# A change to a kernel

A Trainium2 kernel in raw Bass for eight cores. Each change is traced through the code before it is run; then its result is given, and at the end why.

## The inputs

From the reference program:

~~~python
kernel_name = 'mk_perceiver_d2_seqx_r8_d35dc0'
~~~

The reference program's inputs, by name, type and shape, before any split over the cores:

~~~text
x: float32 [4, 128, 128]
ctx_1024: float32 [4, 2048, 128]
mask_BxS2_bf1: bool [4, 2048]
L0_xattn_ln_x_g: float32 [128]
L0_xattn_ln_x_b: float32 [128]
L0_xattn_ln_l_g: float32 [128]
L0_xattn_ln_l_b: float32 [128]
L0_xattn_qn_g: float32 [64]
L0_xattn_kn_g: float32 [64]
L0_xattn_Wq: float32 [128, 1024]
L0_xattn_Wkv: float32 [128, 2048]
L0_xattn_Wout: float32 [1024, 128]
L0_xattn_bout: float32 [128]
L0_attn_Wq: float32 [128, 1024]
L0_attn_bq: float32 [1024]
L0_attn_Wk: float32 [128, 1024]
L0_attn_bk: float32 [1024]
L0_attn_Wv: float32 [128, 1024]
L0_attn_bv: float32 [1024]
L0_attn_Wo: float32 [1024, 128]
L0_attn_bo: float32 [128]
L0_attn_W1: float32 [128, 512]
L0_attn_b1: float32 [512]
L0_attn_W2: float32 [512, 128]
L0_attn_b2: float32 [128]
L0_attn_g1: float32 [128]
L0_attn_be1: float32 [128]
L0_attn_g2: float32 [128]
L0_attn_be2: float32 [128]
L0_ffn_Wqkv: float32 [6, 128, 3072]
L0_ffn_q_scale: float32 [6, 64]
L0_ffn_k_scale: float32 [6, 64]
L0_ffn_Wo: float32 [6, 1024, 128]
L0_ffn_ln_g: float32 [6, 128]
L0_ffn_ln_b: float32 [6, 128]
L0_ffn_W1: float32 [6, 128, 682]
L0_ffn_b1: float32 [6, 682]
L0_ffn_W2: float32 [6, 341, 128]
L0_ffn_b2: float32 [6, 128]
L1_xattn_Wq_c: float32 [128, 128]
L1_xattn_bq_c: float32 [128]
L1_xattn_Wk_s: float32 [128, 128]
L1_xattn_bk_s: float32 [128]
L1_xattn_Wv_s: float32 [128, 128]
L1_xattn_bv_s: float32 [128]
L1_xattn_Wq_s: float32 [128, 128]
L1_xattn_bq_s: float32 [128]
L1_xattn_Wk_c: float32 [128, 128]
L1_xattn_bk_c: float32 [128]
L1_xattn_Wv_c: float32 [128, 128]
L1_xattn_bv_c: float32 [128]
L1_xattn_Wg: float32 [128, 256]
L1_xattn_bg: float32 [128]
L1_attn_Wq: float32 [128, 128]
L1_attn_Wk: float32 [128, 128]
L1_attn_Wv: float32 [128, 128]
L1_attn_Wc: float32 [128, 128]
L1_attn_Ltri: float32 [16, 8, 8]
L1_ffn_router_w: float32 [8, 128]
L1_ffn_router_bias: float32 [8]
L1_ffn_sw1: float32 [128, 256]
L1_ffn_sw3: float32 [128, 256]
L1_ffn_sw2: float32 [256, 128]
L1_ffn_ew1: float32 [8, 128, 128]
L1_ffn_ew2: float32 [8, 128, 128]
~~~

## The kernel

This version passes the check below. Parts that the changes do not touch are left out, as marked.

~~~python
from contextlib import ExitStack
import concourse.bass as bass
import numpy as np
from concourse import mybir
from concourse.alu_op_type import AluOpType as ALU
F32 = mybir.dt.float32
BF16 = mybir.dt.bfloat16
F16 = mybir.dt.float16
U8 = mybir.dt.uint8
U32 = mybir.dt.uint32
ACT = mybir.ActivationFunctionType
AX = mybir.AxisListType
P = 128
# ... lines 14 to 16 left out
N = B * P
D = 128
H = 16
DH = 64
INNER = H * DH
PAIRS = INNER // P
CTX = 2048
CT = CTX // P
# ... lines 25 to 28 left out
        self.eng, self.sem, self.done = eng, sem, 0
    def link(self, ins):
        ins.then_inc(self.sem, 1)
        self.done += 1
        self.eng.wait_ge(self.sem, self.done)
# ... lines 34 to 46 left out
    def sb(self, name, shape, dt=F32):
        return self.ctx.enter_context(self.nc.sbuf_tensor(f"{self.name}_{name}", shape, dt))
    def ps(self, name, shape, dt=F32):
        return self.ctx.enter_context(self.nc.psum_tensor(f"{self.name}_{name}", shape, dt))
    def sem(self, name):
        return self.nc.alloc_semaphore(f"{self.name}_{name}")
class Norm:
# ... lines 54 to 58 left out
    def vector(self, eng, own, src, dst, count, part=None):
        nc = self.nc
        first, end = part or (0, self.tiles)
        for t in range(first, end):
            last = nc.vector.bn_stats(self.stat[:, t, :], src[:, t, :])
        own.link(last)
        for t in range(first, end):
            last = nc.vector.bn_aggr(self.mv[:, t, :], self.stat[:, t, :])
        own.link(last)
        nc.vector.tensor_scalar(self.var[:, first:end], self.mv[:, first:end, 1], 1e-5, None, ALU.add).then_inc(self.var_ready, 1)
        eng.wait_ge(self.rstd_ready, count)
        for t in range(first, end):
            last = nc.vector.tensor_scalar(dst[:, t, :], src[:, t, :], self.mv[:, t, 0:1], self.rstd[:, t:t + 1],
                                           ALU.subtract, ALU.mult)
        return last
    def pool(self, eng, count, part=None):
        first, end = part or (0, self.tiles)
        eng.wait_ge(self.var_ready, count)
        self.nc.gpsimd.tensor_tensor(self.rstd[:, first:end], self.var[:, first:end], self.mhalf[:, 0:end - first], ALU.pow).then_inc(self.rstd_ready, 1)
# ... lines 78 to 94 left out
class TransformerWeights:
    FF = int(D * 4 * 2 / 3)
    FT = (FF + P - 1) // P
    LOADS, CONSTANTS = 8, 3
    def __init__(self, s):
# ... lines 100 to 102 left out
        self.tables, self.band, self.shift = s.sb("lt_tables", [P, 4, DH]), s.sb("lt_band", [P, P]), s.sb("lt_shift", [P, P])
# ... lines 104 to 107 left out
    def load_constants(self, sp, io):
        sp.dma_start(self.tables[:].rearrange("p a n -> p (a n)"), io["rotary"]).then_inc(self.const_in, 16)
        sp.dma_start(self.band[:], io["band"]).then_inc(self.const_in, 16)
        sp.dma_start(self.shift[:], io["shift"]).then_inc(self.const_in, 16)
# ... lines 112 to 131 left out
        self.before = s.sb("ca_before", [P, P])
# ... lines 133 to 160 left out
class ContextSide:
    def __init__(self, s):
        self.raw = s.sb("ctx_raw", [P, CT, D])
        self.k_T, self.q_T = s.sb("ctx_k_T", [P, CTX]), s.sb("ctx_q_T", [P, 2, P])
# ... lines 165 to 172 left out
def latent_cross_attention(nc, io, g):
    KT = CT + 1
    KEYS = KT * P
    NT = KT + 1
    LAG = 3
# ... lines 178 to 183 stand in the diff
    EARLY = 2
    GROUPS = [range(a, min(a + 4, KT)) for a in range(0, KT, 4)]
    NG = len(GROUPS)
# ... lines 187 to 192 stand in the diff
        w_kv = s.sb("w_kv", [P, 2 * INNER])
        w_out = s.sb("w_out", [P, PAIRS, D])
        cols = s.sb("cols", [P, 8])
# ... lines 196 to 206 left out
        xn_T = s.sb("xn_T", [P, KEYS])
        maskb = s.sb("maskb", [P, CTX], U8)
        pen = s.sb("pen", [P, KEYS])
        ss, root, inv, rn = (s.sb(n, [P, 2, H]) for n in ("ss", "root", "inv", "rn"))
        err = s.sb("err", [P, H])
        keys = s.sb("keys", [P, KT, PAIRS, P])
        queries = s.sb("queries", [P, PAIRS, P])
        keys_b = keys[:].bitcast(BF16).rearrange("p t c (k a) -> p t c k a", a=2)
        queries_b = queries[:].bitcast(BF16).rearrange("p c (k a) -> p c k a", a=2)
# ... lines 216 to 219 left out
        p_T = s.sb("p_T", [P, RING, 2, 2, BANK], F16)
        unused = w_q[:].bitcast(BF16)[:, 0:2 * BANK].rearrange("p (e n) -> p e n", e=2)
        sq = prob[:].rearrange("p r e n -> p (r e n)")[:, 0:2 * INNER].rearrange("p (a n) -> p a n", a=2)
# ... lines 223 to 230 stand in the diff
        x_halves = s.sb("x_halves", [P, KT, 2, D + 2], F16)
        flat_xn = xn_T[:]
        att_T = flat_xn[:, 0:INNER].rearrange("p (c q) -> p c q", q=P)
        bound, over = s.sb("bound", [P, 2, D + 1]), s.sb("over", [P, D])
        bounds = keys[:, 0, :, :].rearrange("p c k -> p (c k)")[:, 0:4 * (D + 1)].rearrange("p (a d) -> p a d", a=4)
# ... lines 236 to 238 left out
        bank = s.ps("bank", [P, 8, BANK])
# ... lines 240 to 246 left out
        pen_ready = s.sem("pen_ready")
        proj_ready, sq_ready, ss_ready, root_ready, inv_ready, rn_ready, kn_ready = (s.sem(n) for n in
            ("proj_ready", "sq_ready", "ss_ready", "root_ready", "inv_ready", "rn_ready", "kn_ready"))
# ... lines 250 to 257 stand in the diff
            ("summed", "rsum_ready", "o_even", "o_odd", "o_turned", "oT_ready", "v_ready", "att_ready"))
        latn_ready, latT_turned, latT_ready = s.sem("latn_ready"), s.sem("latT_turned"), s.sem("latT_ready")
        y_ready, x_ready = s.sem("y_ready"), s.sem("x_ready")
        mask_dram = io["mask_BxS2_bf1"]
        x_res, ident = g["x_res"], g["ident"]
        block = ctx.enter_context(nc.Block())
        def rough_banks(p, c):
            first = 2 * (c % 3) if p == 0 else 4
            return first, first + 1
        def sim_banks(u):
            return 2 * (u % 2), 2 * (u % 2) + 1
        def half(e):
            return slice(e * DH, (e + 1) * DH)
        def masked_until(p, c):
            return 2 * (p * NG + c + 1)
# ... lines 273 to 277 left out
        def _(sp):
            for c in range(4):
                tiles = slice(4 * c, 4 * c + 4)
                sp.dma_start(ctx_raw[:, tiles, :], context(slice(0, 1))[:, tiles, :]).then_inc(ctx_in[c], 16)
            sp.dma_start(w_q[:], io["L0_xattn_Wq"]).then_inc(w_q_in, 16)
            sp.dma_start(w_kv[:, 0:INNER], io["L0_xattn_Wkv"][:, 0:INNER]).then_inc(w_k_in, 16)
            for j, n in enumerate(("qn_g", "kn_g")):
                gain_in = io["L0_xattn_" + n]
                for half in range(2):
                    sp.dma_start(cols[half * DH:(half + 1) * DH, 5 + j:6 + j], gain_in.rearrange("(p a) -> p a", a=1)).then_inc(gains_in, 16)
                sp.dma_start(gain_rows[:, j, :], row(gain_in)).then_inc(gains_in, 16)
            sp.dma_start(maskb[:], mask(slice(0, 1))).then_inc(mask_in, 16)
            sp.dma_start(w_kv[:, INNER:], io["L0_xattn_Wkv"][:, INNER:]).then_inc(w_in, 16)
# ... lines 291 to 297 stand in the diff
        AFFINE_LOADS = 8
        @block.gpsimd
        def _(pool):
# ... lines 301 to 305 left out
                nc.gpsimd.tensor_tensor(xn[:, t, :], xn[:, t, :], own_rows[:, 1, :], ALU.add).then_inc(xn_ready, 1)
            nc.gpsimd.memset(pen[:, CTX:KEYS], 0.0)
            latent = slice(CT, CT + 1)
# ... lines 309 to 317 stand in the diff
                        k = (t - 1) % 2
                        pool.wait_ge(inv_ready, t)
                        own.link(nc.gpsimd.tensor_tensor(err[:], inv[:, k, :], inv[:, k, :], ALU.mult))
# ... lines 321 to 326 stand in the diff
                    if 2 <= t < CT + 2:
                        affine_tokens(t - 2)
                nc.gpsimd.tensor_tensor(xn[:, CT, :], lat[:, 0, :], over[:], ALU.mult).then_inc(xn_ready, 1)
# ... lines 330 to 333 left out
                for u in range(UNITS):
                    n = len(GROUPS[u % NG]) * P
# ... lines 336 to 339 left out
        def _(pe):
            def project(b, t):
                if t >= LAG:
                    pe.wait_ge(kn_ready, b * NT + (t - LAG + 1))
# ... lines 344 to 350 left out
                keys = xn_T[:, tile * P:(tile + 1) * P]
                for c in range(2):
                    w = w_q[:, c * BANK:(c + 1) * BANK] if t == 0 else w_kv[:, c * BANK:(c + 1) * BANK]
                    mm = nc.tensor.matmul(bank[:, 2 * (t % LAG) + c, :], keys, w, start=True, stop=True)
                mm.then_inc(proj_ready, 1)
            def turn(b, t):
                pe.wait_ge(kn_ready, b * NT + (t + 1))
                if t == 0:
                    pe.wait_ge(xnT_ready, 5)
                for half in range(2):
                    if t >= 1:
                        pe.wait_ge(kept, 2 * t - 1 + half)
                    for c in range(PAIRS // 2):
                        k = half * (PAIRS // 2) + c
                        mm = nc.tensor.transpose(bank[:, 6 + half, c * P:(c + 1) * P], kn[:, t % 2, k * P:(k + 1) * P], ident[:])
                    mm.then_inc(kn_turned, 1)
            def rough_score(p, c):
                tiles, n = slice(GROUPS[c][0], GROUPS[c][-1] + 1), len(GROUPS[c]) * P
                if p == 0:
                    pe.wait_ge(kept, 2 * (GROUPS[c][-1] + 2))
                    if c < 3:
                        pe.wait_ge(kn_ready, NT - LAG + 1 + c)
                    else:
                        pe.wait_ge(masked, masked_until(0, c - 3))
# ... lines 375 to 381 stand in the diff
                    mm = nc.tensor.matmul(bank[:, rough_banks(p, c)[e], 0:n].rearrange("p (t k) -> p t k", k=P), queries_b[half(e), p, :, 1],
                                          keys_b[half(e), tiles, p, :, 1], start=True, stop=True)
                mm.then_inc(rough_ready, 1)
            def turn_shift(p):
                pe.wait_ge(shift_ready, p + 1)
                nc.tensor.transpose(bank[:, 4, 0:P], shift[:], ident[:]).then_inc(shift_turned, 1)
# ... lines 388 to 407 stand in the diff
                if c >= 2:
                    pe.wait_ge(xnT_ready, c)
                for j in range(4):
                    mm = nc.tensor.transpose(bank[:, 6 + c % 2, j * P:(j + 1) * P], z[:, 4 * c + j, :], ident[:])
                mm.then_inc(zT_ready, 1)
            def gather(u):
                p, c = u // NG, u % NG
# ... lines 415 to 428 left out
            def turn_gathered(p):
                pe.wait_ge(o_even, p + 1)
                pe.wait_ge(o_odd, p + 1)
                if p + 2 < PAIRS:
                    pe.wait_ge(masked, masked_until(p + 2, NG - 1))
# ... lines 434 to 436 left out
            def value(p):
                pe.wait_ge(oT_ready, p + 1)
                for e in range(2):
                    h = 2 * p + e
                    mm = nc.tensor.matmul(bank[half(e), 5, 2 * P:3 * P], w_kv[:, INNER + h * DH:INNER + (h + 1) * DH], o_T[:, e, :],
                                          start=True, stop=True)
                mm.then_inc(v_ready, 1)
            def put_out(pairs):
                pe.wait_ge(att_ready, pairs[-1] + 1)
                for c in pairs:
# ... lines 447 to 455 stand in the diff
                mm = nc.tensor.transpose(bank[:, 5, t * P:(t + 1) * P], lat_n[:, t, :], ident[:])
            mm.then_inc(latT_turned, 1)
            def batch(b):
                for t in range(EARLY, NT + LAG):
                    if t < NT:
# ... lines 461 to 471 stand in the diff
                    p, c = u // NG, u % NG
                    maxima = MAXIMA_AT.get(c, ()) if p + 1 < PAIRS else ()
                    score(p, c)
                    if maxima:
                        rough_score(p + 1, maxima[0])
# ... lines 477 to 484 left out
                    if len(maxima) > 1:
                        rough_score(p + 1, maxima[1])
# ... lines 487 to 492 left out
            for c in range(4):
                turn_context(c)
                stay_warm(WARM[c + 1])
# ... lines 496 to 499 left out
        def _(act):
# ... lines 501 to 506 left out
            def square(b, t):
                act.wait_ge(proj_ready, b * NT + (t + 1))
                if t >= 2:
                    act.wait_ge(ss_ready, b * NT + (t - 1))
                src = bank[:, 2 * (t % LAG):2 * (t % LAG) + 2, :].rearrange("p a n -> p (a n)")
                nc.scalar.activation(sq[:, t % 2, :], src, ACT.Square, scale=DH ** -0.5).then_inc(sq_ready, 1)
            def square_root(b, t):
                act.wait_ge(ss_ready, b * NT + (t + 1))
                nc.scalar.activation(root[:, t % 2, :], ss[:, t % 2, :], ACT.Sqrt).then_inc(root_ready, 1)
            def keep_turned(b, t):
                for h in range(2):
                    act.wait_ge(kn_turned, 2 * t + 1 + h)
                    four = slice(4 * h, 4 * h + 4)
                    if t == 0:
                        act.wait_ge(gain_ready, 1)
                        nc.scalar.activation(queries[:, four, :].rearrange("p c k -> p (c k)"), bank[:, 6 + h, :], ACT.Copy,
                                             scale=cols[:, 4:5]).then_inc(kept, 1)
                    else:
# ... lines 525 to 531 stand in the diff
                act.wait_ge(sim_ready, u + 1)
                if u >= RING:
                    act.wait_ge(low_even, u - RING + 1)
                    act.wait_ge(low_odd, u - RING + 1)
                nc.scalar.activation(prob[:, u % RING, :, 0:n], bank[:, first:first + 2, 0:n], ACT.Exp, bias=exp_bias, scale=unit).then_inc(exp_ready, 1)
            def keep_prob(u):
                n = len(GROUPS[u % NG]) * P
# ... lines 539 to 541 left out
                nc.scalar.copy(p_T[:, u % RING, 0, :, 0:n], prob[:, u % RING, :, 0:n]).then_inc(p_high, 1)
# ... lines 543 to 554 left out
            nc.scalar.copy(xn_T[:, CTX:KEYS], lat_T[:, 0, :]).then_inc(xnT_ready, 1)
# ... lines 556 to 559 left out
            def batch(b):
                for t in range(NT + LAG):
                    if t < NT:
                        square(b, t)
                    if 1 <= t <= NT:
                        square_root(b, t - 1)
                    if t == NT:
                        preload(ACT.Exp)
                    if t >= LAG:
                        keep_turned(b, t - LAG)
# ... lines 570 to 579 stand in the diff
                    exponent(u)
                    keep_prob(u)
                    if c == BEHIND - 1 and p > 0:
# ... lines 583 to 593 left out
        def _(dve):
            own = Chain(dve, dve_own)
            def statistics(src, tiles, at=0):
                for t in tiles:
                    last = nc.vector.bn_stats(stat[:, at + t, :], src[:, t, :])
                own.link(last)
                for t in tiles:
                    last = nc.vector.bn_aggr(mv[:, at + t, :], stat[:, at + t, :])
                own.link(last)
                every = slice(at + tiles[0], at + tiles[-1] + 1)
                nc.vector.tensor_scalar(ve[:, every], mv[:, every, 1], 1e-5, None, ALU.add).then_inc(var_ready, 1)
            def standardise(src, dst, tiles, rstd_count, signal=None, at=0):
                dve.wait_ge(rstd_ready, rstd_count)
                for t in tiles:
                    last = nc.vector.tensor_scalar(dst[:, t, :], src[:, t, :], mv[:, at + t, 0:1], rstd[:, at + t:at + t + 1],
                                                   ALU.subtract, ALU.mult)
                    if signal:
                        last.then_inc(signal, 1)
                return last
# ... lines 613 to 620 stand in the diff
            def normalise(b, t):
                dve.wait_ge(rn_ready, b * NT + (t + 1))
                if t >= 2:
                    dve.wait_ge(kn_turned, 2 * (t - 1))
                src = bank[:, 2 * (t % LAG):2 * (t % LAG) + 2, :].rearrange("p a (h e) -> p (a h) e", e=DH)
                nc.vector.tensor_tensor(kn[:, t % 2, :].rearrange("p (h e) -> p h e", e=DH), src,
                                        rn[:, t % 2, :].unsqueeze(2).to_broadcast([P, H, DH]), ALU.mult).then_inc(kn_ready, 1)
            def weigh_gains():
                dve.wait_ge(gains_in, 16 * GAIN_LOADS)
                own.link(nc.vector.tensor_tensor(gain_rows[:, 0, :], gain_rows[:, 0, :], gain_rows[:, 1, :], ALU.mult))
                nc.vector.tensor_reduce(gain[:, 2:3], gain_rows[:, 0, :], AX.X, ALU.max)
                own.link(nc.vector.tensor_reduce(gain[:, 3:4], gain_rows[:, 0, :], AX.X, ALU.min, negate=True))
# ... lines 633 to 640 left out
            def mask_part(p, c):
                lo, n = c * BANK, len(GROUPS[c]) * P
                dve.wait_ge(rough_ready, p * NG + c + 1)
                for e in range(2):
                    if p + c > 0:
                        dve.wait_ge(masked, masked_until(p, c) - 3 + e)
                    nc.vector.tensor_tensor_reduce(out=unused[:, e, 0:n], in0=bank[:, rough_banks(p, c)[e], 0:n], in1=pen[:, lo:lo + n], scale=1.0,
                                                   scalar=-3e38, op0=ALU.add, op1=ALU.max, accum_out=mx[:, e, c:c + 1]).then_inc(masked, 1)
            def row_max(p):
                dve.wait_ge(masked, masked_until(p, NG - 1))
                if p == 0:
# ... lines 652 to 658 stand in the diff
                nc.vector.tensor_tensor(p_T[:, u % RING, 1, 0, 0:n], prob[:, u % RING, 0, 0:n], p_T[:, u % RING, 0, 0, 0:n],
                                        ALU.subtract).then_inc(low_even, 1)
            def normalise_gathered(p):
                dve.wait_ge(summed, NG * (p + 1))
# ... lines 663 to 670 left out
            def affine():
                dve.wait_ge(affine_in, 16 * AFFINE_LOADS)
                own.link(nc.vector.tensor_tensor(lat[:], lat_n[:], rows[:, 2:3, :].to_broadcast([P, B, D]), ALU.mult))
                nc.vector.tensor_tensor(lat[:], lat[:], rows[:, 3:4, :].to_broadcast([P, B, D]), ALU.add)
            def bound_tokens():
# ... lines 676 to 681 left out
                nc.vector.tensor_tensor(own_rows[:], rows[:, 0:2, :], over[:].unsqueeze(1).to_broadcast([P, 2, D]), ALU.mult).then_inc(over_ready, 1)
# ... lines 683 to 687 left out
            def attention(b):
                for t in range(NT + LAG):
                    if 2 <= t <= NT + 1:
                        normalise(b, t - 2)
                    if 1 <= t <= NT:
                        invert(b, t - 1)
                    if t == 2:
                        dve.wait_ge(mask_in, 16)
                        nc.vector.tensor_scalar(pen[:, 0:CTX].rearrange("a (t p) -> a t p", p=P), maskb[:].rearrange("a (p t) -> a t p", p=P),
# ... lines 697 to 704 stand in the diff
                    p, c = u // NG, u % NG
                    if c == 0 and p > 1:
                        attend(p - 2)
                    if p + 1 < PAIRS:
                        for k in MAXIMA_AT.get(c, ()):
                            mask_part(p + 1, k)
# ... lines 711 to 723 left out
            statistics(x_res, range(B), at=CT)
            measure(0)
            own.link(standardise(x_res, lat, range(B), 1, at=CT))
            statistics(lat, range(B), at=CT)
            measure(1)
            standardise(lat, lat_n, range(B), 3, at=CT).then_inc(latn_ready, 1)
# ... lines 730 to 740 left out
def linear_attention(nc, io, g):
# ... lines 742 to 744 left out
    PH = PAIRS // HALVES
    GROUPS = [range(0, 3), range(3, 6), range(6, PAIRS)]
    K_BANK, V_BANK, Q_BANK, SUM_BANK, MEET_BANK, TURN_BANK = 0, 2, 4, 0, 3, 6
    WARM = (8, 4, 4)
    WO_BANK, XT_BANK, F_BANK, Y_BANK, WARM_BANK = 0, 1, 2, 6, 7
    with ExitStack() as ctx:
# ... lines 751 to 765 left out
        bank = s.ps("bank", [P, 8, BANK])
# ... lines 767 to 775 left out
        x_res, ident = g["x_res"], g["ident"]
        block = ctx.enter_context(nc.Block())
        def part(i):
            return slice(i * BANK, (i + 1) * BANK)
# ... lines 780 to 782 left out
        def kept(n, e):
# ... lines 784 to 799 left out
        def _(pe):
            def stay_warm(n):
                for _ in range(n):
                    nc.tensor.matmul(bank[:, WARM_BANK, 0:P], ident[:], ident[:], start=True, stop=True)
            stay_warm(WARM[0])
# ... lines 805 to 825 left out
            stay_warm(WARM[1])
# ... lines 827 to 846 left out
            stay_warm(WARM[2])
# ... lines 848 to 857 left out
        def _(act):
# ... lines 859 to 863 left out
            nc.scalar.copy(src_T[:], bank[:, K_BANK, 0:P]).then_inc(srcT_ready, 1)
# ... lines 865 to 868 left out
            for i in range(HALVES):
                act.wait_ge(q_proj, i + 1)
                for c in range(PH):
                    p = i * PH + c
                    last = nc.scalar.activation(q_neg[:, p, :], bank[:, Q_BANK + i, c * P:(c + 1) * P], ACT.Relu, bias=col_nq[:, p:p + 1], scale=-1.0)
                mark = own.mark(last)
                for c in range(PH):
                    p = i * PH + c
                    last = nc.scalar.activation(q_pos[:, p, :], bank[:, Q_BANK + i, c * P:(c + 1) * P], ACT.Relu, bias=w.col_q[:, p:p + 1])
                last.then_inc(qpos_ready, 1)
                own.until(mark)
                half = slice(i * PH, (i + 1) * PH)
                nc.scalar.activation(q_exp[:, half, :], q_neg[:, half, :], ACT.Exp, scale=-1.0).then_inc(qexp_ready, 1)
            act.wait_ge(ones_ready, 1)
            for n in range(len(GROUPS)):
                act.wait_ge(kv_made, n + 1)
                nc.scalar.copy(kept(n, 1), sums(n, 1)).then_inc(kv_second, 1)
            nc.scalar.activation(warm[:], ident[:, 0:1], ACT.Gelu)
            act.wait_ge(o_turned, 1)
            nc.scalar.copy(o_T[:, 0:PH, :].rearrange("p c q -> p (c q)"), bank[:, TURN_BANK, :]).then_inc(oT_first, 1)
            act.wait_ge(x1_turned, 1)
            nc.scalar.copy(x1_T[:], bank[:, XT_BANK, 0:P]).then_inc(x1T_ready, 1)
# ... lines 891 to 894 left out
        def _(dve):
# ... lines 896 to 914 left out
            for i in range(HALVES):
                dve.wait_ge(qpos_ready, i + 1)
                dve.wait_ge(qexp_ready, i + 1)
                half = slice(i * PH, (i + 1) * PH)
                nc.vector.tensor_tensor(q_phi[:, half, :], q_pos[:, half, :], q_exp[:, half, :], ALU.add).then_inc(qphi_ready, 1)
            dve.wait_ge(ones_ready, 1)
            for n in range(len(GROUPS)):
                dve.wait_ge(kv_made, n + 1)
                nc.vector.tensor_copy(kept(n, 0), sums(n, 0)).then_inc(kv_first, 1)
            for n, pairs in enumerate(GROUPS):
# ... lines 925 to 927 left out
                heads = slice(2 * pairs[0], 2 * (pairs[0] + m))
                own.link(nc.vector.tensor_scalar(den[:, heads], num[:, :, DH], 1e-6, None, ALU.add))
                own.link(nc.vector.reciprocal(den[:, heads], den[:, heads]))
                nc.vector.tensor_tensor(o_tok[:, pairs[0] * P:(pairs[0] + m) * P].rearrange("p (h n) -> p h n", n=DH), num[:, :, 0:DH],
                                        den[:, heads].unsqueeze(2).to_broadcast([P, 2 * m, DH]), ALU.mult).then_inc(o_ready, 1)
# ... lines 933 to 946 left out
def local_transformer(nc, io, g):
# ... lines 948 to 950 left out
    FF = int(D * 4 * 2 / 3)
# ... lines 952 to 955 left out
    GROUPS = 2
    PG = PAIRS // GROUPS
    UNITS = 2 * GROUPS
    WG = PG * P
    STEPS = 2 * GROUPS
    KEYS, QUERIES = (0, 2), (1, 3)
# ... lines 962 to 965 left out
    OUT_BANK, OUT_TURN_BANK = ((0, 1), (2, 3)), (5, 6)
# ... lines 967 to 969 left out
    with ExitStack() as ctx:
# ... lines 971 to 973 left out
        tables, band, shift = w.tables, w.band, w.shift
# ... lines 975 to 986 left out
        mx = s.sb("mx", [P, UNITS, PG])
# ... lines 988 to 992 left out
        bank = s.ps("bank", [P, 8, BANK])
        small = [bank[:, SMALL_BANK[grp], 0:8 * HG].rearrange("p (a s h) -> p a s h", a=4, h=HG) for grp in range(GROUPS)]
        (dve_own, pool_own, zeros_ready, bf_ready, rot_ready, xc_ready, xT_made, xsT_ready, proj_ready, sq_ready, raw_ready,
         ss_ready, root_ready, rn_ready, key_ready, query_ready, v_made, v_ready) = (s.sem(n) for n in (
# ... lines 997 to 1005 left out
        x_res, ident = g["x_res"], g["ident"]
# ... lines 1007 to 1019 left out
        def _(pool):
# ... lines 1021 to 1031 left out
            for layer in range(LAYERS):
# ... lines 1033 to 1035 left out
                def make_keys(grp):
# ... lines 1037 to 1047 left out
                    nc.gpsimd.tensor_tensor(x, x, rn[:, m, :].unsqueeze(2).to_broadcast(heads), ALU.mult).then_inc(key_ready, 1)
# ... lines 1049 to 1054 left out
        def _(pe):
# ... lines 1056 to 1062 left out
            for layer in range(LAYERS):
# ... lines 1064 to 1067 left out
                def project(m):
                    first = (m % 2 == 0) * INNER + m // 2 * WG
                    nc.tensor.matmul(bank[:, m, :], xs_T[:], w_qkv[:, u, first:first + WG], start=True, stop=True).then_inc(proj_ready, 1)
                def stay_warm(n, at):
                    for i in range(n):
                        nc.tensor.matmul(bank[:, at, :], ident_b[:], band_b[:].unsqueeze(1).to_broadcast([P, PG, P]), start=True, stop=True)
# ... lines 1074 to 1091 left out
                def score(grp):
# ... lines 1093 to 1098 left out
                    for i in range(PG):
                        for e in range(2):
                            half = slice(e * DH, (e + 1) * DH)
# ... lines 1102 to 1187 left out
                for c in range(FT):
                    for lin, to in enumerate((GATE_BANK, LIN_BANK)):
                        first = (1 - lin) * FF + c * P
# ... lines 1191 to 1206 left out
        def _(act):
# ... lines 1208 to 1210 left out
            for layer in range(LAYERS):
# ... lines 1212 to 1218 left out
                def keep_raw(grp):
                    nc.scalar.copy(raw[:, grp, :], bank[:, KEYS[grp], :]).then_inc(raw_ready, 1)
                def square_root(grp):
                    wait(ss_ready, GROUPS, grp + 1)
                    nc.scalar.activation(root[:, 2 * grp:2 * grp + 2, :], small[grp][:, 0], ACT.Sqrt).then_inc(root_ready, 1)
                def keep_keys(grp):
                    wait(key_turned, GROUPS, grp + 1)
                    nc.scalar.copy(k_T[:, pairs(grp), :].rearrange("p c n -> p (c n)"), bank[:, STEP_TURN_BANK[0], :]).then_inc(kT_ready, 1)
                def keep_queries(grp):
                    wait(query_turned, GROUPS, grp + 1)
                    nc.scalar.copy(q_T[:, pairs(grp), :].rearrange("p c n -> p (c n)"), bank[:, STEP_TURN_BANK[1], :]).then_inc(qT_ready, 1)
# ... lines 1230 to 1232 left out
                def keep_prob(j):
                    wait(prob_turned, UNITS, j + 1)
                    nc.scalar.copy(p_T[:, j].rearrange("p c n -> p (c n)"), bank[:, PROB_BANK[j], :]).then_inc(pT_ready, 1)
                def keep_out(grp):
                    wait(out_turned, GROUPS, grp + 1)
                    nc.scalar.copy(o_T[:, pairs(grp), 1:1 + P], bank[:, OUT_TURN_BANK[grp], :].rearrange("p (c n) -> p c n", n=P)).then_inc(oT_ready, 1)
                def keep_values(grp):
                    wait(v_made, GROUPS, grp + 1)
                    nc.scalar.copy(v[:, grp * HG:(grp + 1) * HG, 0:DH], bank[:, V_BANK[grp], :].rearrange("p (h e) -> p h e", e=DH)).then_inc(v_ready, 1)
                wait(xT_made, 1, 1)
                nc.scalar.copy(xs_T[HALF:P, 1:P], bank[HALF:P, XT_BANK, 0:P - 1]).then_inc(xsT_ready, 1)
# ... lines 1244 to 1251 left out
                if beside:
                    act.wait_ge(side_turned, layer + 1)
                    n = len(CONTEXT_TILES[layer]) * P
                    nc.scalar.copy(ctx_T[:, 0:n], bank[:, SIDE_TURN_BANK, 0:n]).then_inc(sideT_ready, 1)
# ... lines 1256 to 1288 left out
        def _(dve):
# ... lines 1290 to 1295 left out
            for layer in range(LAYERS):
# ... lines 1297 to 1303 left out
                def bound_squares(grp, summed):
                    own.until(summed)
                    ss = small[grp][:, 0]
                    nc.vector.tensor_scalar(ss, ss, 1e-24, None, ALU.max).then_inc(ss_ready, 1)
                def rope_and_root(grp):
                    m, two = QUERIES[grp], slice(2 * grp, 2 * grp + 2)
                    heads = [P, HG, DH]
                    ss, norm_of, err, rn_q = (small[grp][:, k] for k in range(4))
# ... lines 1312 to 1336 left out
                    nc.vector.tensor_tensor(x, x, rn_q[:, 1, :].unsqueeze(2).to_broadcast(heads), ALU.mult).then_inc(query_ready, 1)
                def maximum(j):
                    wait(sim_ready, GROUPS, j // 2 + 1)
                    nc.vector.tensor_reduce(mx[:, j, :], bank[:, SCORE_BANK[j], :].rearrange("p (c n) -> p c n", n=P), AX.X, ALU.max).then_inc(max_ready, 1)
                    wait(max_ready, UNITS, j + 1)
                    nc.vector.tensor_tensor(prob[:, j, :].rearrange("p (c n) -> p c n", n=P), bank[:, SCORE_BANK[j], :].rearrange("p (c n) -> p c n", n=P),
                                            mx[:, j, :].unsqueeze(2).to_broadcast([P, PG, P]), ALU.subtract).then_inc(less_ready, 1)
# ... lines 1344 to 1346 left out
                def keep_out(j):
                    grp, e = j // 2, j % 2
                    half = bank[:, OUT_BANK[grp][e], 0:PG * (DH + 1)].rearrange("p (i d) -> p i d", d=DH + 1)
                    wait(pv_ready, UNITS, j + 1)
                    nc.vector.reciprocal(rsum[:, grp, e], half[:, :, DH]).then_inc(rsum_ready, 1)
                    wait(rsum_ready, UNITS, j + 1)
                    nc.vector.tensor_tensor(out[:, grp, :].rearrange("p (i e d) -> p e i d", e=2, d=DH)[:, e], half[:, :, 0:DH],
                                            rsum[:, grp, e].unsqueeze(2).to_broadcast([P, PG, DH]), ALU.mult).then_inc(out_ready, 1)
# ... lines 1355 to 1386 left out
def two_way_attention(nc, io, g):
# ... lines 1388 to 1390 left out
    with ExitStack() as ctx:
# ... lines 1392 to 1400 left out
        top, bias, psumr, rsum = (s.sb(n, [P, B]) for n in ("top", "bias", "psumr", "rsum"))
# ... lines 1402 to 1404 left out
        c_T, both, both_T = s.sb("c_T", [P, B, P]), s.sb("both", [P, B, 2, D]), s.sb("both_T", [P, B, 2, P])
        u, diff = s.sb("u", [P, B, D]), s.sb("diff", [P, B, D])
        bank = s.ps("bank", [P, 8, BANK])
# ... lines 1408 to 1416 left out
        x_res, ident = g["x_res"], g["ident"]
# ... lines 1418 to 1422 left out
        def _(pe):
            def stay_warm(n):
                for _ in range(n):
                    nc.tensor.matmul(bank[:, WARM_BANK, 0:P], ident[:], ident[:], start=True, stop=True)
# ... lines 1427 to 1495 left out
        def _(act):
# ... lines 1497 to 1500 left out
            def keep_prob(c):
                act.wait_ge(p_turned, c + 1)
                nc.scalar.copy(p_T[:, 4 * c:4 * c + 4, :].rearrange("p t q -> p (t q)"), bank[:, c % 2, :]).then_inc(pT_ready, 1)
            def keep_context(b):
                act.wait_ge(c_ready, b + 1)
                nc.scalar.copy(c_T[:, b, :], bank[:, 2, 0:P]).then_inc(cT_ready, 1)
            act.wait_ge(char_turned, 1)
            nc.scalar.copy(char_T[:].rearrange("p b n -> p (b n)"), bank[:, 4, 0:N]).then_inc(charT_ready, 1)
# ... lines 1509 to 1523 left out
            nc.scalar.copy(p2_T[:].rearrange("p b e q -> p (b e q)"), bank[:, 6:8, :].rearrange("p a n -> p (a n)")[:, 0:2 * N]).then_inc(p2T_ready, 1)
            for e in range(2):
                act.wait_ge(both_turned, e + 1)
                nc.scalar.copy(both_T[:, :, e, :], bank[:, 4 + e, 0:N].rearrange("p (b n) -> p b n", b=B)).then_inc(bothT_ready, 1)
# ... lines 1528 to 1530 left out
        def _(dve):
# ... lines 1532 to 1540 left out
            for c in range(CK):
                dve.wait_ge(sc_ready, c + 1)
                last = nc.vector.tensor_reduce(tops[:, c:c + 1], bank[:, 4 + c, :], AX.X, ALU.max)
            own.link(last)
            own.link(nc.vector.tensor_reduce(top[:], tops[:], AX.X, ALU.max))
            nc.vector.tensor_scalar(bias[:], top[:], -SCALE, None, ALU.mult).then_inc(max_ready, 1)
# ... lines 1547 to 1550 left out
            nc.vector.tensor_tensor(prob2[:].rearrange("p b e n -> p (b e) n"), small,
                                    top2[:].rearrange("p b e -> p (b e)").unsqueeze(2).to_broadcast(per_row), ALU.subtract).then_inc(sub2_ready, 1)
# ... lines 1553 to 1564 left out
            nc.vector.tensor_tensor(both[:, :, 0, :], both[:, :, 0, :], rows[:, 0:1, :].to_broadcast([P, B, D]), ALU.add).then_inc(both_ready, 1)
# ... lines 1566 to 1580 left out
def causal_linear_attention(nc, io, g):
# ... lines 1582 to 1584 left out
    XT_BANK, Q_BANK, K_BANK, V_BANK, SUM_BANK, L_BANK, OUT_BANK, WARM_BANK = 0, 1, 2, 3, 4, 6, 7, 7
    WARM = (3, 4)
    with ExitStack() as ctx:
# ... lines 1588 to 1590 left out
        l_raw, l_mask, before = late.l_raw, late.l_mask, late.before
# ... lines 1592 to 1596 left out
        bank = s.ps("bank", [P, 8, BANK])
# ... lines 1598 to 1601 left out
        x_res, ident = g["x_res"], g["ident"]
# ... lines 1603 to 1610 left out
        def _(pe):
            def stay_warm(n):
                for _ in range(n):
                    nc.tensor.matmul(bank[:, WARM_BANK, 0:P], ident[:], ident[:], start=True, stop=True)
# ... lines 1615 to 1653 left out
        def _(dve):
# ... lines 1655 to 1663 left out
            for i in range(HALVES):
# ... lines 1665 to 1667 left out
                last = nc.vector.tensor_reduce(of_half(y[:], i), met[:, i], AX.X, ALU.add)
# ... lines 1669 to 1671 left out
def mixture_of_experts(nc, io, g):
# ... lines 1673 to 1678 left out
    with ExitStack() as ctx:
# ... lines 1680 to 1688 left out
        den, big, half = (s.sb(n, [P, B, 1]) for n in ("den", "big", "half"))
# ... lines 1690 to 1692 left out
        bank = s.ps("bank", [P, 8, BANK])
# ... lines 1694 to 1697 left out
        x_res, ident = g["x_res"], g["ident"]
# ... lines 1699 to 1703 left out
        def _(pe):
            def stay_warm(n):
                for _ in range(n):
                    nc.tensor.matmul(bank[:, WARM_BANK, 0:P], ident[:], ident[:], start=True, stop=True)
# ... lines 1708 to 1752 left out
        def _(dve):
# ... lines 1754 to 1757 left out
            for b in range(B):
                last = nc.vector.max(out=best[:, b, :], in_=sel[:, b, :])
            own.link(last)
            for b in range(B):
                last = nc.vector.max_index(out=idx[:, b, :], in_max=best[:, b, :], in_values=sel[:, b, :])
            indexed = own.mark(last)
            dve.wait_ge(silu_ready, 1)
            first = own.mark(nc.vector.tensor_tensor(silu[:, 0, :], bank[:, 2, 0:N], silu[:, 0, :], ALU.mult))
# ... lines 1766 to 1836 left out
def shape_constants():
    f = np.float32
    half = np.arange(0, DH, 2, dtype=f)
# ... lines 1840 to 1885 left out
        own = {f"in_{n}_dram": np.ascontiguousarray(arrays[f"in_{n}_dram"][b:b + 1]) for n in SPLIT}
# ... lines 1887 to 1892 left out
~~~

## The check

Each version is built for the chip and then run in the instruction-level simulator with its race detector on. The run must end, and the outputs must be finite and agree with the reference within bounds. A version can fail by a data race, a semaphore race, a deadlock, NaN or inf, wrong values, a read of memory that it has not written, or a refusal by the build. The simulator fills memory that was never written with NaN and refuses most reads of bytes that still belong to an earlier tile.

## Change 1, to the kernel above

~~~diff
--- before.py
+++ after.py
@@ -178,6 +178,7 @@
     RING = 3
     BEHIND = 2
     WARM = (24, 1, 2, 2, 0)
+    WARM_TOP = 14
     NORM_MAX = 12.0
     TOP_PROB = 2.0 ** 15
     MARGIN = 1.25
@@ -187,6 +188,8 @@
     UNITS = PAIRS * NG
     MAXIMA_AT = {0: (0, 1), 1: (2,), 2: (3, 4)}
     OUT_AT, TOP_AT = NG - 2, NG - 1
+    TABLE_AT = 8
+    TERMS = 1 + 4
     with ExitStack() as ctx:
         s = Stage(nc, ctx, "xa")
         w_q = s.sb("w_q", [P, INNER])
@@ -223,8 +226,10 @@
         kn = p_T[:].rearrange("p r a e n -> p (r a e n)").bitcast(F32)[:, 0:2 * INNER].rearrange("p (a n) -> p a n", a=2)
         mx = s.sb("mx", [P, 2, NG])
         shift = s.sb("shift", [P, P])
-        shift_T = s.sb("shift_T", [P, 2, P], BF16)
-        mask_T = s.sb("mask_T", [P, KEYS], BF16)
+        shift_T = s.sb("shift_T", [P, 2, 4, P], BF16)
+        tile_of = s.sb("tile_of", [P, 4])
+        mask_rows = s.sb("mask_rows", [P, NG, P])
+        mask_T = s.sb("mask_T", [P, NG, P], BF16)
         rsum = s.sb("rsum", [P, 2])
         o = s.sb("o", [P, 2, D])
         o_T = s.sb("o_T", [P, 2, P])
@@ -250,8 +255,9 @@
         kn_turned, kept = s.sem("kn_turned"), s.sem("kept")
         gain_ready = s.sem("gain_ready")
         over_ready, x_high, x_halved = s.sem("over_ready"), s.sem("x_high"), s.sem("x_halved")
-        rough_ready, masked, shift_set, shift_ready, shift_turned, shiftT_ready, mask_row = (s.sem(n) for n in
-            ("rough_ready", "masked", "shift_set", "shift_ready", "shift_turned", "shiftT_ready", "mask_row"))
+        rough_ready, masked, shift_set, shift_ready, shift_turned, shiftT_ready, mask_in_rows, mask_set = (s.sem(n) for n in
+            ("rough_ready", "masked", "shift_set", "shift_ready", "shift_turned", "shiftT_ready", "mask_in_rows", "mask_set"))
+        sums_ready = s.sem("sums_ready")
         sim_ready, exp_ready, p_high, low_even, low_odd = (s.sem(n) for n in
             ("sim_ready", "exp_ready", "p_high", "low_even", "low_odd"))
         summed, rsum_ready, o_even, o_odd, o_turned, oT_ready, v_ready, att_ready = (s.sem(n) for n in
@@ -291,7 +297,13 @@
             sp.dma_start(w_out[:], io["L0_xattn_Wout"].rearrange("(c p) n -> p c n", p=P)).then_inc(w_in, 16)
             sp.dma_start(rows[:, 4, :], row(io["L0_xattn_bout"])).then_inc(w_in, 16)
             side.load(sp, io)
-            sp.wait_ge(kept, 2)
+            sp.wait_ge(pen_ready, 1)
+            sp.wait_ge(shift_set, 3)
+            for e in range(2):
+                first = e * DH + 1
+                for j in range(4):
+                    sp.dma_start(mask_rows[first + j:first + j + 1, 0:4, :], pen[0:1, 0:CTX].rearrange("a (c j p) -> a j c p", c=4, j=4)[:, j]).then_inc(mask_in_rows, 16)
+                sp.dma_start(mask_rows[first:first + 1, 4, :], pen[0:1, CTX:KEYS]).then_inc(mask_in_rows, 16)
             g["linear"].load(sp, io)
         W_LOADS = 3
         GAIN_LOADS = 6
@@ -309,9 +321,12 @@
             for n, tiles in enumerate((latent, slice(0, 4), latent, slice(4, 8), slice(8, 12), slice(12, 16))):
                 pool.wait_ge(var_ready, n + 1)
                 power(rstd[:, tiles], ve[:, tiles], g["mhalf"][:, 0:tiles.stop - tiles.start]).then_inc(rstd_ready, 1)
-            own.link(nc.gpsimd.memset(shift[:], 0.0))
-            nc.gpsimd.memset(shift[:].rearrange("q (e a) -> q e a", e=2)[:, :, 0:1], 1.0).then_inc(shift_set, 1)
-            nc.gpsimd.memset(mask_T[:], 1.0).then_inc(shift_set, 1)
+            nc.gpsimd.memset(shift[:], 0.0).then_inc(shift_set, 1)
+            own.link(nc.gpsimd.tensor_tensor(tile_of[:], ident[:, 1:5], ident[:, DH + 1:DH + 5], ALU.add))
+            for k in range(2):
+                last = nc.gpsimd.tensor_copy(shift_T[:, k, :, :], tile_of[:].unsqueeze(2).to_broadcast([P, 4, P]))
+            last.then_inc(shift_set, 1)
+            nc.gpsimd.memset(mask_rows[:], 1.0).then_inc(shift_set, 1)
             for b in range(B):
                 for t in range(NT + 1):
                     if t >= 1:
@@ -321,6 +336,12 @@
                         own.link(nc.gpsimd.tensor_tensor(err[:], err[:], ss[:, k, :], ALU.mult))
                         own.link(nc.gpsimd.tensor_scalar(err[:], err[:], -0.5, 1.5, ALU.mult, ALU.add))
                         nc.gpsimd.tensor_tensor(rn[:, k, :], inv[:, k, :], err[:], ALU.mult).then_inc(rn_ready, 1)
+                    if t < NT:
+                        pool.wait_ge(sums_ready, t + 1)
+                        nc.gpsimd.tensor_scalar(ss[:, t % 2, :], ss[:, t % 2, :], 1e-16, None, ALU.max).then_inc(ss_ready, 1)
+                    if t == TABLE_AT:
+                        pool.wait_ge(mask_in_rows, 16 * 10)
+                        nc.gpsimd.tensor_copy(mask_T[:], mask_rows[:]).then_inc(mask_set, 1)
                     if t == 2:
                         pool.wait_ge(zT_ready, 4)
                         pool.wait_ge(over_ready, 1)
@@ -375,7 +396,7 @@
                 elif c > 0:
                     pe.wait_ge(masked, masked_until(p, c - 1))
                 else:
-                    pe.wait_ge(shiftT_ready, p)
+                    pe.wait_ge(shiftT_ready, 2 * p)
                     if p >= 3:
                         pe.wait_ge(att_ready, p - 2)
                 for e in range(2):
@@ -388,20 +409,21 @@
             def score(p, c):
                 u = p * NG + c
                 if c == 0:
-                    pe.wait_ge(shiftT_ready, p + 1)
+                    pe.wait_ge(shiftT_ready, 2 * (p + 1))
                     if p == 0:
-                        pe.wait_ge(mask_row, 2)
+                        pe.wait_ge(mask_set, 1)
                         pe.wait_ge(masked, masked_until(0, NG - 1))
                 if u >= 2:
                     pe.wait_ge(exp_ready, u - 1)
+                n = len(GROUPS[c])
+                for e in range(2):
+                    terms = slice(e * DH, e * DH + TERMS)
+                    nc.tensor.matmul(bank[:, sim_banks(u)[e], 0:n * P].rearrange("k (j q) -> k j q", q=P), mask_T[terms, c, :],
+                                     shift_T[terms, p % 2, 0:n, :], start=True, stop=False)
                 for j, t in enumerate(GROUPS[c]):
                     for e in range(2):
-                        nc.tensor.matmul(bank[:, sim_banks(u)[e], j * P:(j + 1) * P], keys[half(e), t, p, :], queries[half(e), p, :],
-                                         start=True, stop=False)
-                    for e in range(2):
-                        rows_of = slice(e * DH, e * DH + 2)
-                        mm = nc.tensor.matmul(bank[:, sim_banks(u)[e], j * P:(j + 1) * P], mask_T[rows_of, t * P:(t + 1) * P],
-                                              shift_T[rows_of, p % 2, :], start=False, stop=True)
+                        mm = nc.tensor.matmul(bank[:, sim_banks(u)[e], j * P:(j + 1) * P], keys[half(e), t, p, :], queries[half(e), p, :],
+                                              start=False, stop=(j == n - 1))
                 mm.then_inc(sim_ready, 1)
             def turn_context(c):
                 pe.wait_ge(z_ready, 4 * c + 4)
@@ -447,9 +469,9 @@
                     mm = nc.tensor.matmul(bank[:, 3, 0:P], att_T[:, c, :], w_out[:, c, :], start=(c == 0), stop=(c == PAIRS - 1))
                 if pairs[-1] == PAIRS - 1:
                     mm.then_inc(y_ready, 1)
-            def stay_warm(n):
+            def stay_warm(n, at=4):
                 for _ in range(n):
-                    nc.tensor.matmul(bank[:, 4, 0:P], ident[:], ident[:], start=True, stop=True)
+                    nc.tensor.matmul(bank[:, at, 0:P], ident[:], ident[:], start=True, stop=True)
             stay_warm(WARM[0])
             pe.wait_ge(latn_ready, 1)
             for t in range(B):
@@ -461,11 +483,11 @@
                         project(b, t)
                     if t >= LAG:
                         turn(b, t - LAG)
-                    if t == NT + 1:
-                        rough_score(0, 0)
-                        rough_score(0, 1)
+                    if t >= NT and t - NT < 2:
+                        rough_score(0, t - NT)
                 for c in range(2, NG):
                     rough_score(0, c)
+                stay_warm(WARM_TOP, at=7)
                 turn_shift(0)
                 pe.wait_ge(w_in, 16 * W_LOADS)
                 for u in range(UNITS):
@@ -525,7 +547,11 @@
                         nc.scalar.copy(keys[:, t - 1, four, :].rearrange("p c k -> p (c k)"), bank[:, 6 + h, :]).then_inc(kept, 1)
             def keep_shift(p):
                 act.wait_ge(shift_turned, p + 1)
-                nc.scalar.copy(shift_T[:, p % 2, :], bank[:, 4, 0:P]).then_inc(shiftT_ready, 1)
+                if p == 0:
+                    act.wait_ge(shift_set, 2)
+                for e in range(2):
+                    top = slice(e * DH, e * DH + 1)
+                    nc.scalar.copy(shift_T[top, p % 2, :, :], bank[top, 4, 0:P].unsqueeze(1).to_broadcast([1, 4, P])).then_inc(shiftT_ready, 1)
             def exponent(u):
                 n = len(GROUPS[u % NG]) * P
                 first = sim_banks(u)[0]
@@ -570,10 +596,6 @@
                 act.wait_ge(xn_ready, CT + 1)
                 act.wait_ge(proj_ready, NT)
                 nc.scalar.copy(x_halves[:, :, 0, 0:D], xn[:]).then_inc(x_high, 1)
-                act.wait_ge(shift_set, 2)
-                act.wait_ge(pen_ready, 1)
-                for e in range(2):
-                    nc.scalar.copy(mask_T[e * DH:e * DH + 1, :], pen[e * DH:e * DH + 1, :]).then_inc(mask_row, 1)
                 keep_shift(0)
                 for u in range(UNITS):
                     p, c = u // NG, u % NG
@@ -613,8 +635,7 @@
             def reduce(b, t):
                 dve.wait_ge(sq_ready, t + 1)
                 head = sq[:, t % 2, :].rearrange("p (h e) -> p h e", e=DH)
-                own.link(nc.vector.tensor_reduce(ss[:, t % 2, :], head, AX.X, ALU.add))
-                nc.vector.tensor_scalar(ss[:, t % 2, :], ss[:, t % 2, :], 1e-16, None, ALU.max).then_inc(ss_ready, 1)
+                nc.vector.tensor_reduce(ss[:, t % 2, :], head, AX.X, ALU.add).then_inc(sums_ready, 1)
             def invert(b, t):
                 dve.wait_ge(root_ready, b * NT + (t + 1))
                 nc.vector.reciprocal(inv[:, t % 2, :], root[:, t % 2, :]).then_inc(inv_ready, 1)
@@ -652,7 +673,7 @@
                     dve.wait_ge(shift_set, 1)
                 else:
                     dve.wait_ge(shift_turned, p)
-                nc.vector.tensor_reduce(shift[:].rearrange("q (e a) -> q e a", e=2)[:, :, 1], mx[:], AX.X, ALU.max, negate=True).then_inc(shift_ready, 1)
+                nc.vector.tensor_reduce(shift[:].rearrange("q (e a) -> q e a", e=2)[:, :, 0], mx[:], AX.X, ALU.max, negate=True).then_inc(shift_ready, 1)
             def keep_low(u):
                 n = len(GROUPS[u % NG]) * P
                 dve.wait_ge(p_high, u + 1)
@@ -697,8 +718,10 @@
                                                 1.0, BIG, ALU.subtract, ALU.mult).then_inc(pen_ready, 1)
                     if t < NT:
                         reduce(b, t)
-                dve.wait_ge(pen_ready, b + 1)
-                for c in range(NG):
+                    elif t - NT < 2:
+                        dve.wait_ge(pen_ready, 1)
+                        mask_part(0, t - NT)
+                for c in range(2, NG):
                     mask_part(0, c)
                 row_max(0)
                 for u in range(UNITS):
~~~

### Trace

1. Hunks, in diff order.
   - `WARM_TOP`, `TABLE_AT = 8`, `TERMS = 5`: constants.
   - Buffers: `shift_T` becomes [P,2,4,P] bf16; new `tile_of` and `mask_rows`; `mask_T` becomes [P,NG,P] bf16.
   - Semaphores: `mask_row` goes; `mask_in_rows`, `mask_set`, `sums_ready` come.
   - SP: the wait `kept, 2` becomes `pen_ready, 1` and `shift_set, 3`, followed by ten SBUF-to-SBUF DMAs.
   - Pool: new initialisation of `shift`, `tile_of`, `shift_T`, `mask_rows`; the maximum on `ss`; the copy into `mask_T` at t = 8.
   - PE: doubled `shiftT_ready` counts, one mask matmul per bank first in `score`, `stay_warm(..., at=7)`, rough scores 0 and 1 at t = 18 and 19.
   - ACT: `keep_shift` writes two rows; the mask copies go.
   - DVE: `reduce` loses its maximum; `mask_part(0,0)` and `(0,1)` move into the loop; `row_max` writes column 0.

2. Sizes. CTX = 2048, CT = 16, KT = 17, NT = 18, NG = 5, with groups of 4,4,4,4,1 tiles. Per partition, `shift_T` grows by 1536 bytes, `mask_rows` adds 2560, `tile_of` adds 16, `mask_T` shrinks from 4352 to 1280. The net is about 1 KiB and the total cannot be formed.

3. DMAs. For each e there are four `mask_rows[first + j...]` transfers and one for index 4, so ten, 160 counts, matching `16 * 10`. The source view "(c j p) -> a j c p" indexed at j is [1,4,128], like the destination. `pen` is stored as t*128+p, so row 1+j, index c, holds tile 4c+j. Row 1, index 4, takes `pen[0:1, CTX:KEYS]`, the zeros that Pool set. Are both parts of `pen` and the background ready? `pen_ready` covers the DVE part. `shift_set` 3 comes from the memset of `mask_rows`, behind the `pen` memset on Pool with a linked wait between. All destination bytes are disjoint. Only the full count is waited for, as the Trainium skill's DMA page requires.

4. The removed SP wait `kept, 2` guarded the start of `g["linear"].load`. Does it protect bytes? That load's body is left out; no printed line gives it a buffer shared with this stage. The point stays a small unknown.

5. Pool initialisation. `shift_set` reaches 1 after `shift`, 2 after both `shift_T` copies, 3 after `mask_rows`, all on one engine. DVE waits for 1, ACT for 2, SP for 3. `tile_of` is linked before the copies read it. Is `ident` ready for Pool? PE runs `stay_warm(WARM[0])` on `ident` with no wait printed between its definitions and that call, so it is ready at block entry. Row 1+j and row 65+j of `tile_of` are one at j; rows 0 and 64 are zero.

6. `keep_shift`. `row_max` puts the negated maxima in columns 0 and 64 of `shift`, and the transpose puts them in rows 0 and 64 of bank 4. ACT copies each row, broadcast four times, to partitions 0 and 64. It waits for `shift_set` 2 first at p = 0. Each p now gives two increments; PE waits for `2 * (p + 1)` before scoring and `2 * p` before bank 4 is rewritten. For p = 2, slot 0 is rewritten after `shift_turned` 3, from a transpose PE issues behind the scores of p = 0. The Trainium skill's TensorE page says matmuls complete in program order. This closes.

7. Values in `score`. Contracting rows 0..4: row 0 of `mask_T` is one, times the shift; row 1+j is the penalty, times one only in tile j. The output [key, (j q)] is shift plus penalty for the right tile. For c = 4, n = 1: rows 2..4 meet zeros. The same holds at 64..68. Both operands are bf16, as before, 512 columns at most, one bank.

8. Does the accumulation survive with one start? `start=True` on the mask matmul clears that bank's bits and sets them on columns 0..n*P-1 of all 128 partitions. Each key matmul with `start=False` then adds to its own slice once. e = 0 and e = 1 use different banks, so neither clears the other. By the Trainium skill's PSUM page the last-matmul flag changes nothing on hardware, so there the stop at j = n-1 alone does no harm. The first write still stands behind `exp_ready, u - 1`; at u = 0 it stands behind `mask_set` and all ten `masked` increments.

9. `ss` moved to Pool. Trip t = 0: DVE reduces, `sums_ready` 1, Pool bounds, `ss_ready` 1; ACT takes the root in its trip t = 1. Trip t = 1: DVE inverts 0 after `root_ready` 1; Pool waits for `inv_ready` 1, makes `rn`, then waits for `sums_ready` 2. Does DVE's reduce(t) overwrite `ss[t%2]` too early? In trip t, `normalise(t-2)` waits for `rn_ready` t-1, which Pool gives after its linked read of that slot; ACT's read precedes `root_ready` t-1. ACT's `square(t)` waits for `ss_ready` t-1, now after the reduction of t-2 through Pool, so `sq` is safe too. At t = 17 Pool gives `ss_ready` 18; at t = 18 it only makes `rn`.

10. Pool waits inside the loop. At t = 8 it needs 160, from SP, which needs `pen_ready` (DVE trip 2) and `shift_set` (before the loop). At t = 2 the context waits follow `ss_ready` 3, so DVE's `invert(2)` is not held. SP's earlier loads show no wait, though `side.load` is left out. No cycle appears.

11. Moved rough work. PE at t = 18: turn(15) needs `kn_ready` 16 and `kept` 29 and 30; rough 0 needs `kept` 10 and `kn_ready` 16. `normalise(15)` is DVE trip 17 and ACT's `keep_turned(14)` is trip 17, so both exist. DVE trip 18: normalise(16), invert(17), then `mask_part(0,0)` waits for `rough_ready` 1, which PE can supply. PE at t = 19: turn(16) needs `kn_ready` 17 and `kept` 31 and 32; rough 1 needs `kn_ready` 17. DVE trip 19: normalise(17) needs `rn_ready` 18 and `kn_turned` 32, then `rough_ready` 2. PE's turn(17) then has `kn_ready` 18. There is no deadlock.

12. Banks there. Rough 0 writes banks 0,1, last projected at t = 15 and read by normalise(15): `kn_ready` 16. Rough 1 writes 2,3 of t = 16: `kn_ready` 17. Rough 2 writes 4,5 of t = 17: `kn_ready` 18. Rough 3 and 4 wait for `masked` 2 and 4. `unused` lies on `w_q`, whose one reader, project(0), is long behind.

13. `stay_warm(14, at=7)`. Is bank 7 still being read by ACT's keep of turn(17)? The preceding rough_score(0,4) waited for `kept` 36, the last keep. It closes.

14. Removed ACT lines: no printed line still uses `mask_row`, and `mask_set` orders the new table for PE. `pen_ready, 1` on DVE equals the old count for the one batch that the unscaled `sq_ready, t + 1` implies.

15. Weighing: no fault was found. The riskiest new access is the mask table read by the first score matmul, closed by `pe.wait_ge(mask_set, 1)` behind `pool.wait_ge(mask_in_rows, 16 * 10)`. Unseen load bodies and the space total are the remaining risk. The forecast is a pass.

Verdict before the run: it passes the check (chance of passing: 86 in 100).

### Result

The version passed the check. It also gave the right result on a Trainium2 chip.

## Why change 1 passed

A near version failed with a data race:

~~~text
RaceCondition: Serialization hazard (Pool instruction with Q7 core 4 reading SBUF partitions 64-79 then Pool instruction with Q7 core 0 reading SBUF partitions 64-79): the earlier instruction is Pool instruction #13 and engine Pool is only synchronized with Pool instructions through #11 when the current instruction issues; two Q7 cores both reading, or both writing, the same 16 SBUF partitions at the same time can corrupt data and hang the Pool engine (seen on trn2 hardware). Make the Pool engine wait for the earlier instruction's completion before it issues the current one.
Earlier instruction:
[cut]
~~~

From that version to this one:

~~~diff
--- before.py
+++ after.py
@@ -228,4 +228,5 @@
         shift = s.sb("shift", [P, P])
         shift_T = s.sb("shift_T", [P, 2, 4, P], BF16)
+        tile_of = s.sb("tile_of", [P, 4])
         mask_rows = s.sb("mask_rows", [P, NG, P])
         mask_T = s.sb("mask_T", [P, NG, P], BF16)
@@ -322,8 +323,7 @@
                 power(rstd[:, tiles], ve[:, tiles], g["mhalf"][:, 0:tiles.stop - tiles.start]).then_inc(rstd_ready, 1)
             nc.gpsimd.memset(shift[:], 0.0).then_inc(shift_set, 1)
-            for e in range(2):
-                tile_of = ident[half(e), e * DH + 1:e * DH + 5].unsqueeze(2).to_broadcast([DH, 4, P])
-                for k in range(2):
-                    last = nc.gpsimd.tensor_copy(shift_T[half(e), k, :, :], tile_of)
+            own.link(nc.gpsimd.tensor_tensor(tile_of[:], ident[:, 1:5], ident[:, DH + 1:DH + 5], ALU.add))
+            for k in range(2):
+                last = nc.gpsimd.tensor_copy(shift_T[:, k, :, :], tile_of[:].unsqueeze(2).to_broadcast([P, 4, P]))
             last.then_inc(shift_set, 1)
             nc.gpsimd.memset(mask_rows[:], 1.0).then_inc(shift_set, 1)
~~~

The easiest place to break was the Pool code that fills the background of `shift_T`. The near version copied by halves: for e = 1 the operands `shift_T[half(e), k, :, :]` and `ident[half(e), ...]` start at partition 64. In a Pool compute instruction the Q7 cores are counted from the operand's start partition, so there core 0 works on partitions 64-79, while in an instruction starting at 0 core 4 does. The message reports that conflict: core 4 reading 64-79, then core 0 reading 64-79, with Pool synchronized only through #11 when the earlier instruction is #13. The later one is a copy with e = 1: among the printed Pool reads only its source `ident[half(e), ...]` starts at partition 64. The earlier one is cut off from the message; the copies with e = 0 read only partitions 0-63, so it is a Pool read from partition 0 issued before them, such as a `power` call.

The passing version keeps every new Pool operand at partition 0 over all 128 partitions: `tile_of[:]`, `ident[:, 1:5]`, `ident[:, DH + 1:DH + 5]`, `shift_T[:, k, :, :]`, `mask_rows[:]`, `mask_T[:]`, `ss[:, t % 2, :]`. Each core then keeps its own 16 partitions. The sum of the two `ident` slices builds both halves' rows at once, and `own.link` makes Pool wait for it before the copies read it. The start-partition rule is a settled fact about Pool; the hazard comes from the message.

The trace in hindsight. The forecast was right, but the Pool risk that broke the near version was never examined. Step 5 checked values, counts and the link on `tile_of`, and did not ask which Q7 core touches which partitions; full-partition operands close that.

Recounted: 10 transfers give 160; `shift_T` grows from 512 to 2048 bytes; `mask_T` goes from 4352 to 1280; `kept` totals 36.

Step 15 named `mask_set` as the riskiest access, which is sound but not where the near version fell. Step 4 (the removed `kept, 2`) and the space total in step 2 rested on left-out lines; the pass settles both for the check, and the chip run gave the right result. Step 10 also left `side.load` open, settled likewise.

To carry over. When a change adds Pool compute instructions on a partition slice, count the Q7 cores from each operand's start partition and check that neighbouring unsynchronized Pool instructions do not put two cores on the same 16 partitions; full-partition operands starting at 0 avoid it.
